# A change to a kernel

A Trainium2 kernel in raw Bass for eight cores. Each change is traced through the code before it is run; then its result is given, and at the end why.

## The inputs

From the reference program:

~~~python
kernel_name = 'mk_hybrid_d1_jaxref_1024_637ef4'
~~~

The reference program's inputs, by name, type and shape, before any split over the cores:

~~~text
L0_attn_a_x: float32 [4, 8192, 1024]
L0_attn_a_W_proj: float32 [4096, 1024]
L0_attn_a_A: float32 [1, 1, 1024]
L0_attn_a_Bp: float32 [1, 1024, 1]
L0_attn_a_D: float32 [1]
L0_attn_a_W_delta: float32 [1024, 1024]
L0_attn_a_b_delta: float32 [1024]
L0_attn_b_Wq: float32 [1024, 1024]
L0_attn_b_bq: float32 [1024]
L0_attn_b_Wk: float32 [1024, 1024]
L0_attn_b_bk: float32 [1024]
L0_attn_b_Wv: float32 [1024, 1024]
L0_attn_b_bv: float32 [1024]
L0_ffn_W: float32 [1024, 1024]
L0_ffn_b: float32 [1024]
L0_ffn_lora_down: float32 [4, 100]
L0_ffn_lora_up: float32 [50, 4]
L0_ffn_down_aux: float32 [100, 1024]
L0_ffn_up_aux: float32 [1024, 50]
~~~

## The kernel

This version passes the check below. Parts that the changes do not touch are left out, as marked.

~~~python
from contextlib import ExitStack
import numpy as np
import ml_dtypes
import concourse.bass as bass
import concourse.mybir as mybir
from concourse.bass_utils import run_bass_kernel_spmd
F32 = mybir.dt.float32
BF16 = mybir.dt.bfloat16
AX = mybir.AxisListType.X
AF = mybir.ActivationFunctionType
ALU = mybir.AluOpType
NT = 64
NQ = 32
KR = 4
NS = KR * NQ
LAST = (KR - 1) * NQ
EPS = 1e-5
ISQ = 1.0 / 32.0
NXN = 12
FOLD_AT = {2: 1, 3: 3, 4: 3, 5: 3, 6: 3, 7: 3}
def folds_before(g):
    return sum(n for k, n in FOLD_AT.items() if k < g)
CHUNK = (0, 2, 1, 3)
def chunk_piece(r, q):
    if r == 0:
        return q - 14 if 14 <= q < 30 else None
    a, b = q * 10 // 16, (q + 1) * 10 // 16
    return a if b > a and a < 16 else None
class Arena:
    def __init__(self, nc, at):
        self.nc, self.at = nc, at
    def new(self, name, shape, dt):
        size = int(np.prod(shape[1:])) * (2 if dt == BF16 else 4)
        t = self.nc.alloc_sbuf_tensor_at(name, shape, dt, offset=self.at)
        self.at += (size + 31) // 32 * 32
        return t
def landed(e, sems, i):
    n = len(sems)
    e.wait_ge(sems[i % n], 16 * (i // n + 1))
def out_rows(h):
    return np.concatenate([np.arange(128 * i + 64 * h, 128 * i + 64 * h + 64) for i in range(NT)])
def build():
    nc = bass.Bass("TRN2", target_bir_lowering=False)
    def dram_in(n, s, dt=F32):
        return nc.dram_tensor(n, s, dt, kind="ExternalInput").ap()
    def scratch(n, s, dt=F32):
        return nc.dram_tensor(n, s, dt, kind="Internal").ap()
# ... lines 48 to 54 left out
    rows_d = dram_in("rows", [5, 1024])
# ... lines 56 to 61 left out
    out_d = nc.dram_tensor("out", [4096, 1024], F32, kind="ExternalOutput").ap()
# ... lines 63 to 95 left out
    bf_bc = base.new("bf_bc", [128, 1024], F32)
# ... lines 97 to 100 left out
    A1_bc = z1.new("A1_bc", [128, 1024], F32)
    bd_bc = z1.new("bd_bc", [128, 1024], F32)
# ... lines 103 to 106 left out
    R2 = z2.new("R2", [128, 1024], F32)
    BC = z2.new("BC", [128, 1024], F32)
# ... lines 109 to 112 left out
    st = Arena(nc, stage_at)
    stg = [st.new(f"stg{p}", [128, 1024], F32) for p in range(3)]
    prod = nc.alloc_sbuf_tensor_at("prod", [128, 3712], F32, offset=stage_at)
    xn_at = p1.at
# ... lines 117 to 136 left out
    D_ = [p2.new(f"dl{p}", [128, 1024], F32) for p in range(2)]
    p2_at, p2.at = p2.at, xn_at
    s2 = Arena(nc, stage_at)
    E_ = [s2.new(f"ea{p}", [128, 1024], F32) for p in range(2)]
# ... lines 141 to 145 left out
    x2 = [p2.new(f"x2_{p}", [128, 1024], F32) for p in range(2)]
    xn3b = [p2.new(f"xn3b{p}", [128, 1024], BF16) for p in range(2)]
    assert p2.at <= wc_at, (p2.at, wc_at)
    p2b = Arena(nc, p2_at)
    xn2b = p2b.new("xn2b", [128, 1024], BF16)
    xn2T = [p2b.new(f"xn2T{p}", [128, 8, 128], BF16) for p in range(2)]
    sq3 = p2b.new("sq3", [128, 1024], BF16)
    Cs = p2b.new("Cs", [128, 1024], F32)
    assert p2b.at <= xn_at
    p2c = Arena(nc, wc_at)
    Wq = p2c.new("Wq", [128, 8, 1024], BF16)
    Wk = p2c.new("Wk", [128, 8, 1024], BF16)
    M = nc.alloc_sbuf_tensor_at("M", [128, 8, 1024], BF16, offset=zone1)
    qa = Arena(nc, zone1 + 16384)
    qo0 = qa.new("qo0", [128, 4, 8, 128], BF16)
    xqT = [qa.new(f"xqT{p}", [128, 8, 512], BF16) for p in range(2)]
    qo = [qo0, qa.new("qo1", [128, 4, 8, 128], BF16)]
    bkB = qa.new("bkB", [128, 8, 128], BF16)
    ch = [Arena(nc, zone2), Arena(nc, zone1)]
    KT = [ch[p].new(f"KT{p}", [128, 16, 8, 128], BF16) for p in range(2)]
    V = [ch[p].new(f"V{p}", [128, 16, 1024], BF16) for p in range(2)]
# ... lines 167 to 169 left out
    P = [at.new(f"P{p}", [128, 2048], BF16) for p in range(2)]
    PT = [at.new(f"PT{p}", [128, 16, 128], BF16) for p in range(2)]
# ... lines 172 to 178 left out
    WvT = lr.new("WvT", [128, 8, 1024], BF16)
    x2l = [lr.new(f"x2l{p}", [128, 1024], F32) for p in range(2)]
    x3 = [lr.new(f"x3_{p}", [128, 1024], F32) for p in range(2)]
# ... lines 182 to 184 left out
    znT = [lr.new(f"znT{p}", [128, 8, 128], BF16) for p in range(2)]
# ... lines 186 to 188 left out
    END = max(at.at, over1, p2c.at)
    assert END <= 229368, (END, at.at, over1, p2c.at)
    def banks(*named):
        with ExitStack() as st:
            return [st.enter_context(nc.psum_tensor(n, [128, 512 * k], F32)) for n, k in named]
# ... lines 194 to 200 left out
    PS, PV, EP = banks(("PS", 4), ("PV", 2), ("EP", 2))
    S = nc.alloc_semaphore
    def ring(n, k):
        return [S(f"{n}{p}") for p in range(k)]
    cb_ld, cf_ld, row_ld, eps_v = S("cb_ld"), S("cf_ld"), S("row_ld"), S("eps_v")
    lora_ld = S("lora_ld")
    stg_ld = ring("stg_ld", 3)
    stg_p = S("stg_p")
# ... lines 209 to 211 left out
    bs1_v, mv1_v, r1_s, nm1_v, xn1_s = S("bs1_v"), S("mv1_v"), S("r1_s"), S("nm1_v"), S("xn1_s")
    g02_mm, g35_mm = S("g02_mm"), S("g35_mm")
    ra_mm, rb_mm, rc_mm, ra_v, rb_v, rc_v = (S(n) for n in ("ra_mm", "rb_mm", "rc_mm", "ra_v", "rb_v", "rc_v"))
    f_mm, f_cp, r1a_s = S("f_mm"), S("f_cp"), S("r1a_s")
    srow_cp, scol_mm, scol_v, shl_v = S("srow_cp"), S("scol_mm"), S("scol_v"), S("shl_v")
    row_v, prod_v, rsum_v, diag_v = S("row_v"), S("prod_v"), S("rsum_v"), S("diag_v")
# ... lines 218 to 236 left out
    s_mm, mx_v, mm_v, nbk_v, nb_v, al_s, ex_s, l_v = (S(n) for n in (
        "s_mm", "mx_v", "mm_v", "nbk_v", "nb_v", "al_s", "ex_s", "l_v"))
    rl_v, alp_v = S("rl_v"), S("alp_v")
    PT_ld = ring("PT_ld", 2)
    pv_mm, z_v = S("pv_mm"), S("z_v")
    z_st, zl_ld = ring("z_st", 2), ring("zl_ld", 2)
    zp_p, znT_ld = S("zp_p"), ring("znT_ld", 2)
    wv_mm, x2l_ld, x2b_p, x3_v = S("wv_mm"), ring("x2l_ld", 2), S("x2b_p"), S("x3_v")
    bs4_v, mv4_v, r4a_s, r4b_s, nm4_v, xn4_s = (S(n) for n in ("bs4_v", "mv4_v", "r4a_s", "r4b_s", "nm4_v", "xn4_s"))
    xn4T_ld = ring("xn4T_ld", 2)
    x3f_p, f2_mm, ot_v = S("x3f_p"), S("f2_mm"), S("ot_v")
    o_st = ring("o_st", 2)
    def product(t, out, lhs, rhs, sem):
        for h in range(2):
            for k in range(8):
                ins = t.matmul(out[:, h * 512:(h + 1) * 512], lhs(k), rhs(k, h), start=(k == 0), stop=(k == 7))
        ins.then_inc(sem, 1)
    def halves(w):
        return lambda k, h: w[:, k, h * 512:(h + 1) * 512]
    def ffn_out(q):
        return EP[:, :] if q < NQ - 5 else PS[:, 0:1024]
    def tensor_lora_down(t):
        t.wait_ge(lora_ld, 64)
        for h in range(2):
            ins = t.matmul(LoA[0:4, h * 512:(h + 1) * 512], ldT[:, :], da_sb[:, h * 512:(h + 1) * 512],
                           start=True, stop=True)
        ins.then_inc(lora_mm, 1)
    def tensor_lora_up(t):
        t.wait_ge(lora_cp, 1)
        for h in range(2):
            ins = t.matmul(LoB[0:50, h * 512:(h + 1) * 512], luT[:, :], t1[:, h * 512:(h + 1) * 512],
                           start=True, stop=True)
        ins.then_inc(lora_mm, 1)
    def tensor_lora_block(t, m):
        lo_ps = (LoA, LoB)[m % 2]
        t.wait_ge(lora_cp, 2)
        if m >= 2 and m % 2 == 0:
            t.wait_ge(lora_cp, 2 + m // 2)
        if m >= 2 and m % 2 == 1:
            t.wait_ge(lora_v, m // 2)
        for h in range(2):
            ins = t.matmul(lo_ps[:, h * 512:(h + 1) * 512], t2[:, m * 128:(m + 1) * 128],
                           uaT[:, h * 512:(h + 1) * 512], start=True, stop=True)
        ins.then_inc(lora_mm, 1)
    def tensor_pass1(t):
        t.wait_ge(cb_ld, 16)
        fold = 0
        def block(ps, c0, n, i, row, col, first, last):
            xn = xn1[i % NXN]
            return t.matmul(ps[:, c0:c0 + n], xn[:, row * 128:(row + 1) * 128], xn[:, col * 128:col * 128 + n],
                            start=first, stop=last)
        def rows_0_1(i):
            t.wait_ge(xn1_s, i + 1)
            xn = xn1[i % NXN]
            block(G0, 0, 512, i, 0, 0, i == 0, i == NT - 1)
            block(G1, 0, 512, i, 0, 4, i == 0, i == NT - 1)
            block(G2, 0, 512, i, 1, 1, i == 0, i == NT - 1)
            t.matmul(Srow[0:2, :], half0, xn[:, 0:512], start=(i == 0), stop=False)
            return t.matmul(Srow[0:2, :], half1, xn[:, 512:1024], start=False, stop=(i == NT - 1))
        def rows_2_4(i):
            block(G3, 0, 512, i, 2, 2, i == 0, i == NT - 1)
            block(G4, 0, 512, i, 3, 3, i == 0, i == NT - 1)
            return block(G5, 0, 512, i, 4, 4, i == 0, i == NT - 1)
        def rotating(g, parts, sem):
            for row, col, c0, n in parts:
                for i in range(8 * g, 8 * g + 8):
                    ins = block(rot, c0, n, i, row, col, i == 8 * g, i == 8 * g + 7)
            ins.then_inc(sem, 1)
        def fold_half(u):
            m, h = u // 2, u % 2
            if u == 0:
                t.wait_ge(stg_p, 16)
            for k in range(8):
                ins = t.matmul(rot[:, :], Wp0[:, k, m * 128:(m + 1) * 128], WdT[:, k, h * 512:(h + 1) * 512],
                               start=(k == 0), stop=(k == 7))
            ins.then_inc(f_mm, 1)
        for g in range(8):
            nf = FOLD_AT.get(g, 0)
# ... lines 315 to 365 left out
    def column_sum(t):
        t.wait_ge(srow_cp, 1)
        t.wait_ge(cf_ld, 16)
        for j in range(4):
            ins = t.matmul(Srow[:, 2 * j:2 * j + 2], s_row[:, j * 128:(j + 1) * 128], sel2, start=True, stop=True)
        ins.then_inc(scol_mm, 1)
    def tensor_sums(t):
        t.wait_ge(shl_v, 2)
        t.wait_ge(row_v, 1)
        t.wait_ge(prod_v, 3)
        for h in range(2):
            for j, s_ in enumerate((s_hi, s_lo)):
                for k in range(8):
                    ins = t.matmul(PCs[:, h * 512:(h + 1) * 512], s_[:, k, :], WcT[:, k, h * 512:(h + 1) * 512],
                                   start=(j == 0 and k == 0), stop=(j == 1 and k == 7))
        ins.then_inc(cs_mm, 1)
    PRODS = []
# ... lines 383 to 403 left out
    def tensor_delta(t, i):
        landed(t, xnT_ld, i)
        if i == 0:
            t.wait_ge(prod_v, 5)
            t.wait_ge(row_v, 5)
            t.wait_ge(f_cp, 16)
        elif i == 1:
            t.wait_ge(zb_v, 1)
        else:
            t.wait_ge(cs_v, i - 1)
        product(t, PZ, lambda k: xnT[i % 5][:, k, :], halves(W_dd), z_mm)
    def tensor_total(t, i):
        t.wait_ge(g_v, i + 1)
        t.wait_ge(zb_v, min(i + 2, NT))
        for h in range(2):
            ins = t.matmul(PZ[:, h * 512:(h + 1) * 512], ones_b, g_[i % 2][:, h * 512:(h + 1) * 512],
                           start=True, stop=True)
        ins.then_inc(c_mm, 1)
    def tensor_y(t, i):
        if i == 0:
            t.wait_ge(stg_p, 48)
            t.wait_ge(rc_v, 8)
            t.wait_ge(prod_v, 6)
# ... lines 427 to 438 left out
    def tensor_ffn(t, i):
        landed(t, xn2T_ld, i)
        if i == 0:
            t.wait_ge(r2_v, 1)
        else:
            t.wait_ge(x2_v, i)
        product(t, PF, lambda k: xn2T[i % 2][:, k, :], halves(W_eff), ff_mm)
# ... lines 446 to 453 left out
        elif u in (10, 11):
# ... lines 455 to 499 left out
    def queries(t, v, ps):
        j, e = v // 8, v % 8
        if e == 0:
            t.wait_ge(xqT_ld[j % 2], 64 * (j // 2 + 1))
        for k in range(8):
            ins = t.matmul(ps, M[:, k, e * 128:(e + 1) * 128], xqT[j % 2][:, k, :], start=(k == 0), stop=(k == 7))
        ins.then_inc(q_mm, 1)
    def tensor_attention(t):
        def scores(m):
            r, q = m // NQ, m % NQ
            if m < 3:
                t.wait_ge(q_cp, 8)
                lhs = qo[0][:, m, :, :]
            else:
                landed(t, qT_ld, m - 3)
                lhs = qT[m % 3]
            if q == 0:
                t.wait_ge(KT_ld[r % 2], 256 * (r // 2 + 1))
            if m == 0:
                t.wait_ge(c2_v, 1)
                t.wait_ge(s0_v, 1)
                t.wait_ge(ccol_v, 2)
            else:
                t.wait_ge(ex_s, m)
            for b in range(4):
                for c in range(8):
                    ins = t.matmul(PS[:, b * 512:(b + 1) * 512], lhs[:, c, :],
                                   KT[r % 2][:, 4 * b:4 * b + 4, c, :], start=(c == 0), stop=(c == 7))
                ins.then_inc(s_mm, 1)
        def values(n):
            r, q = n // NQ, n % NQ
            landed(t, PT_ld, n)
            if q == 0:
                t.wait_ge(V_ld[r % 2], 256 * (r // 2 + 1))
            if n == 0:
                t.wait_ge(q_cp, 8)
            else:
                t.wait_ge(z_v, n)
            for j in range(16):
                for h in range(2):
                    ins = t.matmul(PV[:, h * 512:(h + 1) * 512], PT[n % 2][:, j, :],
                                   V[r % 2][:, j, h * 512:(h + 1) * 512], start=(j == 0), stop=(j == 15))
            ins.then_inc(pv_mm, 1)
        def project(q):
            landed(t, znT_ld, q)
            if q == 0:
                t.wait_ge(wv_ld, 128)
            if q >= 2:
                t.wait_ge(ot_v, min(q - 1, NQ - 5))
                t.wait_ge(x3_v, q)
            elif q == 1:
                t.wait_ge(x3_v, 1)
            product(t, EP, lambda k: znT[q % 2][:, k, :], halves(WvT), wv_mm)
        def ffn(q):
            landed(t, xn4T_ld, q)
            if q < NQ - 5:
                t.wait_ge(x3_v, q + 2)
            else:
                t.wait_ge(ex_s, NS)
            if q > 0:
                t.wait_ge(ot_v, q)
            product(t, ffn_out(q), lambda k: xn4T[q % 2][:, k, :], halves(W_eff), f2_mm)
        for n in range(-2, NS + 3):
            if n + 2 < NS:
                scores(n + 2)
            if n < 12:
                for v in range(16 + 4 * n, 20 + 4 * n):
                    if v < 10:
                        t.wait_ge(q_cp, 8)
                    else:
                        t.wait_ge(q_cp, v - 1)
                    queries(t, v, EP[:, (v % 2) * 512:(v % 2) * 512 + 512])
            if n - 3 >= LAST:
                ffn(n - 3 - LAST)
            if 0 <= n < NS:
                values(n)
            if LAST <= n - 1 < NS:
                project(n - 1 - LAST)
    def stats(v, src, st, bs_v, done, out, out_v):
        v.bn_stats(st[:, 0:6], src[:, 0:512]).then_inc(bs_v, 1)
        v.bn_stats(st[:, 6:12], src[:, 512:1024]).then_inc(bs_v, 1)
        v.wait_ge(bs_v, done)
        v.bn_aggr(out, st[:, :]).then_inc(out_v, 1)
    def vector_pass1(v):
        v.memset(s_eps[:, :], EPS).then_inc(eps_v, 1)
        v.memset(rp[:, :, :], 0.0).then_inc(eps_v, 1)
        def add_rot(g, j, mm, sem):
            v.wait_ge(mm, g + 1)
            if g == 0:
                v.tensor_copy(racc[:, j, :], rot[:, :]).then_inc(sem, 1)
            else:
                v.wait_ge(sem, g)
                v.tensor_add(racc[:, j, :], racc[:, j, :], rot[:, :]).then_inc(sem, 1)
        for b in range(NT // 2):
            for i in (2 * b, 2 * b + 1):
                landed(v, x_ld, i)
                stats(v, xr[i % 6], bst[i % 4], bs1_v, 2 * i + 2, mv1[:, i, :], mv1_v)
            if b >= 4 and b % 4 == 0:
                add_rot(b // 4 - 1, 0, ra_mm, ra_v)
            if b >= 5 and b % 4 == 1:
                add_rot(b // 4 - 1, 1, rb_mm, rb_v)
            if b >= 6 and b % 4 == 2:
                add_rot(b // 4 - 1, 2, rc_mm, rc_v)
            v.wait_ge(r1_s, 2 * b + 2)
            v.scalar_tensor_tensor(nm1[:, 2 * b:2 * b + 2], mv1[:, 2 * b:2 * b + 2, 0], -1.0, r1[:, 2 * b:2 * b + 2],
                                   ALU.mult, ALU.mult).then_inc(nm1_v, 2)
            if b == 3:
                for m in (1, 3, 5, 7):
                    v.wait_ge(lora_mm, 3 + m)
                    v.tensor_copy(W_eff[:, m, :], LoB[:, :]).then_inc(lora_v, 1)
        def row_part(j, src, a, b, n):
            v.wait_ge(row_v, j)
            v.scalar_tensor_tensor(junk1[:, 0:n], src, 1.0, WcN[:, a, b * 128:b * 128 + n], ALU.mult, ALU.mult,
                                   accum_out=rp[:, a, ROWS_OF[a]:ROWS_OF[a] + 1]).then_inc(row_v, 1)
            ROWS_OF[a] += 1
        def product_part(j, src, a):
            at_, first, n = PRODS[j]
            v.tensor_mul(prod[:, at_:at_ + n], src, WcT[:, a, first:first + n]).then_inc(prod_v, 1)
        ROWS_OF = [0] * 8
        v.wait_ge(stg_p, 48)
        v.wait_ge(g02_mm, 1)
        v.wait_ge(eps_v, 2)
        add_rot(7, 0, ra_mm, ra_v)
        product_part(0, G0[:, :], 0)
        product_part(1, G1[:, :], 0)
        product_part(2, G2[:, 128:512], 1)
        row_part(0, G2[:, :], 1, 1, 512)
        v.wait_ge(scol_mm, 1)
        v.tensor_copy(scol[:, 0:4], Srow[:, 0:8:2]).then_inc(scol_v, 1)
        v.tensor_copy(scol[:, 4:8], Srow[:, 1:8:2]).then_inc(scol_v, 1)
        v.wait_ge(scol_v, 2)
        v.tensor_copy(s_hi[:, :, :], scol[:, :].to_broadcast([128, 8, 128])).then_inc(shl_v, 1)
        v.wait_ge(shl_v, 1)
        v.tensor_sub(s_lo[:, :, :], scol[:, :].to_broadcast([128, 8, 128]), s_hi[:, :, :]).then_inc(shl_v, 1)
        add_rot(7, 1, rb_mm, rb_v)
        row_part(1, G0[:, 128:512], 0, 1, 384)
# ... lines 636 to 663 left out
    def vector_tables(v):
        v.wait_ge(row_ld, 80)
        v.wait_ge(cs_mm, 1)
        v.tensor_mul(BCp[:, :], BC[:, :], PCs[:, :]).then_inc(bc_v, 1)
        v.wait_ge(uc_mm, 1)
        v.tensor_mul(R2[:, :], R2[:, :], PU[:, :]).then_inc(r2_v, 1)
    def vector_pass2(v):
        def x2_add(i):
            v.wait_ge(ff_mm, i + 1)
            v.wait_ge(x1b_p, i + 1)
            if i >= 2:
                if i - 2 < NT:
                    landed(v, x2_st, i - 2)
                v.wait_ge(xn3_s, i - 1)
            m = mv3[i % 2]
            v.scalar_tensor_tensor(x2[i % 2][:, :], PF[:, :], 1.0, x1b[i % 2][:, :], ALU.mult, ALU.add,
                                   accum_out=m[:, 0:1]).then_inc(x2_v, 1)
        def mean3(i):
            m = mv3[i % 2]
            v.wait_ge(x2_v, i + 1)
            v.scalar_tensor_tensor(m[:, 4:5], m[:, 0:1], -1.0 / 1048576.0, m[:, 0:1], ALU.mult,
                                   ALU.mult).then_inc(m3_v, 1)
            v.wait_ge(m3_v, i + 1)
            v.tensor_scalar_add(m[:, 4:5], m[:, 4:5], EPS).then_inc(e3_v, 1)
        def scaled(i):
            v.wait_ge(dl_s, i + 1)
            if i == 0:
                v.wait_ge(bc_v, 1)
            if i >= 2:
                v.wait_ge(y_mm, i - 1)
                v.wait_ge(c_mm, i - 1)
            v.tensor_mul(g_[i % 2][:, :], D_[i % 2][:, :], BCp[:, :]).then_inc(g_v, 1)
        def x1_add(i):
            v.wait_ge(y_mm, i + 1)
            v.wait_ge(u_p, i + 1)
            if i >= 2:
                v.wait_ge(xn2_s, i - 1)
                v.wait_ge(x1b_p, i - 1)
            v.tensor_add(x1[i % 2][:, :], PY[:, :], E_[i % 2][:, :]).then_inc(x1_v, 1)
        def running(i):
            landed(v, x_ld, NT + i)
            if i == 0:
                v.tensor_copy(u1b[:, :], xr[(NT + i) % 6][:, :]).then_inc(u1_v, 1)
            else:
                v.wait_ge(cs_v, i)
                v.wait_ge(u_p, i)
                v.tensor_add(u1b[:, :], Cs[:, :], xr[(NT + i) % 6][:, :]).then_inc(u1_v, 1)
        def carry(i):
            v.wait_ge(c_mm, i + 1)
            if i == 0:
                v.tensor_copy(Cs[:, :], PZ[:, :]).then_inc(cs_v, 1)
            else:
                v.tensor_add(Cs[:, :], Cs[:, :], PZ[:, :]).then_inc(cs_v, 1)
        def stats2(i):
            v.wait_ge(x1_v, i + 1)
            stats(v, x1[i % 2], bst[2 + i % 2], bs2_v, 2 * i + 2, mv2[i % 2][:, 0:2], mv2_v)
        def delta_in(i):
            v.wait_ge(z_mm, i + 1)
            if i >= 2:
                v.wait_ge(da_p, i - 1)
            v.tensor_add(D_[i % 2][:, :], PZ[:, :], bd_bc[:, :]).then_inc(zb_v, 1)
        def prepare_qk():
            v.tensor_copy(bqh[:, :, 0], bqT).then_inc(bq_v, 1)
            v.wait_ge(bq_v, 1)
            v.tensor_sub(bqh[:, :, 1], bqT, bqh[:, :, 0]).then_inc(bq_v, 1)
            v.tensor_mul(dotb[:, 0:8], bqT, bkT).then_inc(dot_v, 1)
            v.wait_ge(dot_v, 1)
            v.reduce_sum(dotb[:, 8:9], dotb[:, 0:8], AX).then_inc(dot_v, 1)
# ... lines 732 to 752 left out
    def vector_queries(v):
        v.tensor_copy(bkB[:, :, :], bkT.to_broadcast([128, 8, 128])).then_inc(bk_v, 1)
        v.wait_ge(c_done, 1)
        v.tensor_copy(c_col[:, :], Pc[:, 0:16:2]).then_inc(ccol_v, 1)
        v.wait_ge(ccol_v, 1)
        v.tensor_add(c_col[:, :], c_col[:, :], Pc[:, 1:16:2]).then_inc(ccol_v, 1)
        v.wait_ge(c2_done, 1)
        v.tensor_copy(c2b[:, :], Pc2[:, :]).then_inc(c2_v, 1)
        v.wait_ge(s0_mm, 1)
        v.tensor_scalar_mul(dotb[:, 9:10], Ps0[:, 0:1], ISQ).then_inc(s0_v, 1)
        v.wait_ge(c2_v, 1)
        v.wait_ge(s0_v, 1)
    def vector_attention(v):
        def key_bias(q):
            landed(v, xo_ld, q)
            if q > 0:
                v.wait_ge(kq_v, q)
            v.scalar_tensor_tensor(junk2[:, :], xo[q % 2][:, :], ISQ, c2b[:, :], ALU.mult, ALU.mult,
                                   accum_out=kap[:, q:q + 1]).then_inc(kq_v, 1)
            v.wait_ge(kq_v, q + 1)
            v.tensor_scalar_add(kap[:, q:q + 1], kap[:, q:q + 1], dotb[:, 9:10]).then_inc(kap_v, 1)
        def queries_out(u):
            j, e = u // 8, u % 8
            v.wait_ge(q_mm, u + 1)
            if e == 0 and j >= 2:
                landed(v, q_st, j - 2)
            v.tensor_scalar_add(qo[j % 2][:, :, e, :], EP[:, (u % 2) * 512:(u % 2) * 512 + 512],
                                c_col[:, e:e + 1]).then_inc(q_cp, 1)
        def maxima(m, h):
            v.wait_ge(s_mm, 4 * m + 2 * h + 2)
            v.reduce_max(mxs[:, m % 4, h:h + 1], PS[:, h * 1024:(h + 1) * 1024], AX).then_inc(mx_v, 1)
        def bias(m):
            r, q, ms = m // NQ, m % NQ, mxs[:, m % 4, :]
# ... lines 786 to 794 left out
            else:
                v.wait_ge(nb_v, m - NQ + 1)
                v.scalar_tensor_tensor(nb[r % 2][:, q:q + 1], ms[:, 2:3], -ISQ, nb[(r - 1) % 2][:, q:q + 1],
                                       ALU.mult, ALU.min).then_inc(nb_v, 1)
        def normalizer(m):
            r, q, c = m // NQ, m % NQ, m % 4
            if r == 0:
                return
            v.wait_ge(ex_s, m + 1)
            v.wait_ge(al_s, m - NQ + 1)
            if r > 1:
                v.wait_ge(l_v, m - 2 * NQ + 1)
            v.scalar_tensor_tensor(l_run[:, q:q + 1], l_run[:, q:q + 1], al[:, c:c + 1], ls[:, c:c + 1],
                                   ALU.mult, ALU.add).then_inc(l_v, 1)
            if r == KR - 1:
                v.wait_ge(l_v, m - NQ + 1)
                v.reciprocal(rl[:, c:c + 1], l_run[:, q:q + 1]).then_inc(rl_v, 1)
                v.wait_ge(rl_v, q + 1)
                v.tensor_mul(alp[:, c:c + 1], al[:, c:c + 1], rl[:, c:c + 1]).then_inc(alp_v, 1)
        def sums(n):
            r, p = n // NQ, n % 2
            v.wait_ge(pv_mm, n + 1)
            if r == KR - 1:
                q = n - LAST
                v.wait_ge(zp_p, q + 1)
                if q >= 2:
                    landed(v, znT_ld, q - 2)
                v.scalar_tensor_tensor(zn[p][:, :], PV[:, :], rl[:, n % 4:n % 4 + 1], zl[p][:, :], ALU.mult,
                                       ALU.add).then_inc(z_v, 1)
                return
            if n >= 2:
                landed(v, z_st, n - 2)
            if r == 0:
                v.tensor_copy(zs[p][:, :], PV[:, :]).then_inc(z_v, 1)
            else:
                landed(v, zl_ld, n - NQ)
                v.scalar_tensor_tensor(zs[p][:, :], zl[p][:, :], al[:, n % 4:n % 4 + 1], PV[:, :], ALU.mult,
                                       ALU.add).then_inc(z_v, 1)
        def x3_add(q):
            v.wait_ge(wv_mm, q + 1)
            v.wait_ge(x2b_p, q + 1)
            if q >= 2:
                v.wait_ge(xn4_s, q - 1)
                v.wait_ge(x3f_p, q - 1)
            v.tensor_add(x3[q % 2][:, :], EP[:, :], x2l[q % 2][:, :]).then_inc(x3_v, 1)
            v.wait_ge(x3_v, q + 1)
            stats(v, x3[q % 2], bst[q % 2], bs4_v, 2 * q + 2, mv4[q % 2][:, 0:2], mv4_v)
        def shift4(q):
            v.wait_ge(r4b_s, q + 1)
            m = mv4[q % 2]
            v.scalar_tensor_tensor(m[:, 3:4], m[:, 0:1], -1.0, m[:, 2:3], ALU.mult, ALU.mult).then_inc(nm4_v, 1)
        def out_add(q):
            v.wait_ge(f2_mm, q + 1)
            v.wait_ge(x3f_p, q + 1)
            if q >= 2:
                landed(v, o_st, q - 2)
            v.tensor_add(ot[q % 2][:, :], ffn_out(q), x3f[q % 2][:, :]).then_inc(ot_v, 1)
        key_bias(0)
        for n in range(-2, NS + 4):
            if 0 <= n - 1 < LAST:
                sums(n - 1)
            if LAST <= n - 2 < NS:
                x3_add(n - 2 - LAST)
            if n + 2 < NS:
                maxima(n + 2, 0)
            if LAST <= n - 2 < NS:
                shift4(n - 2 - LAST)
            if n + 2 < NS:
                maxima(n + 2, 1)
                bias(n + 2)
            if n < 12:
                for u in range(16 + 4 * n, 20 + 4 * n):
                    queries_out(u)
            if n + 3 < NQ:
                key_bias(n + 3)
            if LAST <= n - 3 < NS:
                out_add(n - 3 - LAST)
            if n + 2 < NS:
                normalizer(n + 2)
            if LAST <= n < NS:
                sums(n)
    def inv_std(s, src, out, sem_a, sem_b, count, inc):
        s.activation(out, src, AF.Ln, bias=s_eps[:, :]).then_inc(sem_a, inc)
        s.wait_ge(sem_a, count)
        s.activation(out, out, AF.Exp, scale=-0.5).then_inc(sem_b, inc)
    def scalar_pass1(s):
        s.preload_act_table_set("natural_log_exp_and_others")
        s.wait_ge(eps_v, 1)
        def fold_copy(u):
            m, h = u // 2, u % 2
            s.wait_ge(f_mm, u + 1)
            s.copy(W_dd[:, m, h * 512:(h + 1) * 512], rot[:, :]).then_inc(f_cp, 1)
        fold = 0
        for b in range(NT // 2 + 4):
            if b < NT // 2:
# ... lines 890 to 892 left out
                for i in (2 * b, 2 * b + 1):
                    if i >= NXN:
                        s.wait_ge(rc_mm, (i - NXN) // 8 + 1)
                    s.activation(xn1[i % NXN][:, :], xr[i % 6][:, :], AF.Identity, bias=nm1[:, i:i + 1],
                                 scale=r1[:, i:i + 1]).then_inc(xn1_s, 1)
            if b == 1:
                s.wait_ge(lora_mm, 1)
# ... lines 900 to 921 left out
        def normal1(i):
            landed(s, x_ld, NT + i)
            if i >= 1:
                landed(s, xnT_ld, i - 1)
            s.activation(xnb[:, :], xr[(NT + i) % 6][:, :], AF.Identity, bias=nm1[:, i:i + 1],
                         scale=r1[:, i:i + 1]).then_inc(xnb_s, 1)
        def softplus(i):
            s.wait_ge(zb_v, i + 1)
            s.activation(D_[i % 2][:, :], D_[i % 2][:, :], AF.Exp).then_inc(e_s, 1)
            s.wait_ge(e_s, i + 1)
            s.activation(D_[i % 2][:, :], D_[i % 2][:, :], AF.Ln, bias=1.0).then_inc(dl_s, 1)
        def decay(i):
            s.wait_ge(da_p, i + 1)
            s.activation(E_[i % 2][:, :], E_[i % 2][:, :], AF.Exp).then_inc(ea_s, 1)
        def normal2(i):
            s.wait_ge(mv2_v, i + 1)
            m = mv2[i % 2]
            s.activation(m[:, 3:4], m[:, 0:1], AF.Identity, scale=-1.0).then_inc(n2_s, 1)
            inv_std(s, m[:, 1:2], m[:, 2:3], r2a_s, r2b_s, i + 1, 1)
            s.wait_ge(r2b_s, i + 1)
            s.activation(m[:, 4:5], m[:, 3:4], AF.Identity, scale=m[:, 2:3]).then_inc(n2_s, 1)
            s.wait_ge(n2_s, 2 * i + 2)
            if i >= 1:
                landed(s, xn2T_ld, i - 1)
            s.activation(xn2b[:, :], x1[i % 2][:, :], AF.Identity, bias=m[:, 4:5],
                         scale=m[:, 2:3]).then_inc(xn2_s, 1)
        def square3(i):
            m = mv3[i % 2]
            s.wait_ge(x2_v, i + 1)
            if i >= 1:
                s.wait_ge(q3_s, i)
            s.activation(sq3[:, :], x2[i % 2][:, :], AF.Square, accum_out=m[:, 1:2]).then_inc(q3_s, 1)
            s.activation(m[:, 3:4], m[:, 0:1], AF.Identity, scale=-1.0 / 1024.0).then_inc(n3_s, 1)
        def rstd3(i):
            m = mv3[i % 2]
            s.wait_ge(q3_s, i + 1)
            s.wait_ge(e3_v, i + 1)
            s.activation(m[:, 2:3], m[:, 1:2], AF.Ln, bias=m[:, 4:5], scale=1.0 / 1024.0).then_inc(r3a_s, 1)
            s.wait_ge(r3a_s, i + 1)
            s.activation(m[:, 2:3], m[:, 2:3], AF.Exp, scale=-0.5).then_inc(r3b_s, 1)
            s.wait_ge(r3b_s, i + 1)
            s.activation(m[:, 5:6], m[:, 3:4], AF.Identity, scale=m[:, 2:3]).then_inc(n3_s, 1)
        def normal3(i):
            s.wait_ge(n3_s, 2 * i + 2)
            m = mv3[i % 2]
            if i >= 2:
                s.wait_ge(xn3_st[i % 2], 32 * (i // 2))
            s.activation(xn3b[i % 2][:, :], x2[i % 2][:, :], AF.Identity, bias=m[:, 5:6],
                         scale=m[:, 2:3]).then_inc(xn3_s, 1)
        def fold_qk_copy(u):
            m, h = u // 2, u % 2
            s.wait_ge(m_mm, u + 1)
            ps = Mq[u % 2] if u < 8 else Mq[u % 4]
            s.copy(M[:, m, h * 512:(h + 1) * 512], ps[:, :]).then_inc(m_cp, 1)
# ... lines 976 to 994 left out
    def scalar_queries(s):
        s.wait_ge(ccol_v, 2)
        for e in range(8):
            s.wait_ge(q_mm, e + 1)
            s.activation(qo[0][:, :, e, :], Mq[e % 4][:, :], AF.Identity, bias=c_col[:, e:e + 1],
                         scale=1.0).then_inc(q_cp, 1)
    def scalar_attention(s):
        def probs(m):
            r, q, c = m // NQ, m % NQ, m % 4
            s.wait_ge(nb_v, m + 1)
            if r > 0:
                s.activation(al[:, c:c + 1], nb[(r - 1) % 2][:, q:q + 1], AF.Exp, bias=nb[r % 2][:, q:q + 1],
                             scale=-1.0).then_inc(al_s, 1)
            if m >= 2:
                landed(s, PT_ld, m - 2)
            acc = l_run[:, q:q + 1] if r == 0 else ls[:, c:c + 1]
            s.activation(P[m % 2][:, :], PS[:, :], AF.Exp, bias=nb[r % 2][:, q:q + 1], scale=ISQ,
                         accum_out=acc).then_inc(ex_s, 1)
        def normal4(q):
            s.wait_ge(mv4_v, q + 1)
            m = mv4[q % 2]
            inv_std(s, m[:, 1:2], m[:, 2:3], r4a_s, r4b_s, q + 1, 1)
            s.wait_ge(nm4_v, q + 1)
            if q >= 2:
                landed(s, xn4T_ld, q - 2)
            s.activation(xn4[q % 2][:, :], x3[q % 2][:, :], AF.Identity, bias=m[:, 3:4],
                         scale=m[:, 2:3]).then_inc(xn4_s, 1)
        for n in range(-2, NS + 2):
            if LAST <= n - 2 < NS:
                normal4(n - 2 - LAST)
            if n + 2 < NS:
                probs(n + 2)
    def rows_of(w_d, k0, k1):
        return w_d[k0 * 128:k1 * 128, :].rearrange("(k p) c -> p k c", p=128)
    def gpsimd_pass1(g):
        for out, src in ((ldT, ldT_d), (da_sb, da_d), (luT, luT_d), (uaT, uaT_d)):
            g.dma_start(out=out[:, :], in_=src[:, :]).then_inc(lora_ld, 16)
        def ask(u):
            src = (wp0_d, wdT_d, wcT_d, wcN_d, wT_d, wrT_d)[u // 8]
            k = u % 8
            if u >= 3:
                g.wait_ge(stg_p, u - 2)
            g.dma_start(out=stg[u % 3][:, :], in_=src[k * 128:(k + 1) * 128, :]).then_inc(stg_ld[u % 3], 16)
        def take(u):
            k = u % 8
            if u == 16:
                g.wait_ge(lora_mm, 10)
            if u == 32:
                g.wait_ge(lora_cp, 6)
                g.wait_ge(lora_v, 4)
                g.wait_ge(cf_ld, 16)
            landed(g, stg_ld, u)
            st = stg[u % 3]
            if u < 32:
                g.tensor_copy((Wp0, WdT, WcT, WcN)[u // 8][:, k, :], st[:, :]).then_inc(stg_p, 1)
            elif u < 40:
                g.tensor_add(W_eff[:, k, :], W_eff[:, k, :], st[:, :]).then_inc(stg_p, 1)
            else:
                g.tensor_scalar_mul(WrT[:, k, :], st[:, :], Dcol).then_inc(stg_p, 1)
        g.wait_ge(xn1_s, 2)
        for u in range(48):
            ask(u)
            if u >= 2:
                take(u - 2)
        take(46)
        take(47)
    def gpsimd_pass2(g):
        def decay_in(i):
            g.wait_ge(dl_s, i + 1)
            if i >= 2:
                g.wait_ge(x1_v, i - 1)
            g.tensor_mul(E_[i % 2][:, :], D_[i % 2][:, :], A1_bc[:, :]).then_inc(da_p, 1)
        def x1_bias(i):
            g.wait_ge(x1_v, i + 1)
            if i >= 2:
                g.wait_ge(x2_v, i - 1)
            g.tensor_add(x1b[i % 2][:, :], x1[i % 2][:, :], bf_bc[:, :]).then_inc(x1b_p, 1)
        def decay_out(i):
            g.wait_ge(ea_s, i + 1)
            if i == 0:
                g.wait_ge(r2_v, 1)
            g.tensor_mul(E_[i % 2][:, :], E_[i % 2][:, :], R2[:, :]).then_inc(t_p, 1)
        def with_x(i):
            g.wait_ge(u1_v, i + 1)
            g.wait_ge(t_p, i + 1)
            g.tensor_add(E_[i % 2][:, :], E_[i % 2][:, :], u1b[:, :]).then_inc(u_p, 1)
        for n in range(-3, NT):
            if n + 3 < NT:
                if n == -3:
                    g.wait_ge(uc_mm, 1)
                    g.wait_ge(row_ld, 80)
                g.wait_ge(u1_v, n + 4)
                decay_in(n + 3)
            if 0 <= n + 1 < NT:
                x1_bias(n + 1)
            if n + 3 < NT:
                decay_out(n + 3)
                with_x(n + 3)
            if 4 <= n < 20:
                k = (n - 4) // 2
                w, w_d = ((Wq, wq_d), (Wk, wk_d))[n % 2]
                g.dma_start(out=w[:, k, :], in_=w_d[k * 128:(k + 1) * 128, :]).then_inc(wqk_ld, 16)
    def load_v(g, c, j):
        g.dma_start(out=V[c % 2][:, j, :], in_=sc_xn3[16 * CHUNK[c] + j, :, :]).then_inc(V_ld[c % 2], 16)
    def store_q(g, j):
        g.wait_ge(q_cp, 8 * (j + 1))
        g.dma_start(out=sc_qT[4 * j:4 * j + 4, :, :].rearrange("a p c -> p a c"),
                    in_=qo[j % 2][:, :, :, :]).then_inc(q_st[j % 2], 16)
    def load_xo(g, q):
        if q >= 2:
            g.wait_ge(kq_v, q - 1)
        g.dma_start(out=xo[q % 2][:, :], in_=sc_xn3[q, :, :]).then_inc(xo_ld[q % 2], 16)
    def load_qT(g, m):
        if m >= 6:
            g.wait_ge(s_mm, 4 * (m - 2))
        if m < NQ and (m == 3 or m % 4 == 0):
            landed(g, q_st, m // 4)
        g.dma_start(out=qT[m % 3][:, :, :], in_=sc_qT[m % NQ, :, :]).then_inc(qT_ld[m % 3], 16)
    def gpsimd_queries(g):
# ... lines 1114 to 1123 left out
        load_qT(g, 3)
        g.dma_start(out=bv_bc[:, :], in_=rows_d[4:5, :].to_broadcast([128, 1024])).then_inc(bv_ld, 16)
    def gpsimd_attention(g):
        def x2_load(q):
            if q >= 2:
                g.wait_ge(x3_v, q - 1)
            if q == 0:
                g.wait_ge(pv_mm, LAST)
                for p in range(2):
                    g.wait_ge(x2_st[p], 16 * NT // 2)
            g.dma_start(out=x2l[q % 2][:, :], in_=sc_x2[q, :, :]).then_inc(x2l_ld[q % 2], 16)
        for n in range(-2, NS + 4):
            r, q = n // NQ, n % NQ
# ... lines 1137 to 1143 left out
            if -1 <= n < 12 and n % 2 == 1:
                store_q(g, 2 + n // 2)
            if NQ <= n + 1 < NS:
                if n + 1 == NQ:
                    g.wait_ge(kq_v, NQ)
                g.wait_ge(z_v, n)
                landed(g, z_st, n + 1 - NQ)
                g.dma_start(out=zl[(n + 1) % 2][:, :], in_=sc_z[(n + 1) % NQ, :, :]).then_inc(zl_ld[(n + 1) % 2], 16)
            if 0 <= n < LAST and chunk_piece(r, q) is not None:
                if chunk_piece(r, q) == 0 and r == 0:
                    g.wait_ge(q_cp, 64)
                    for p in range(2):
                        g.wait_ge(q_st[p], 64)
                elif chunk_piece(r, q) == 0:
                    g.wait_ge(pv_mm, NQ * r)
                load_v(g, r + 1, chunk_piece(r, q))
            if n == LAST:
                g.wait_ge(pv_mm, LAST)
                for k in range(8):
                    g.dma_start(out=WvT[:, k, :], in_=wvT_d[k * 128:(k + 1) * 128, :]).then_inc(wv_ld, 16)
            if LAST <= n < NS:
                x2_load(n - LAST)
                g.wait_ge(alp_v, n - LAST + 1)
                landed(g, zl_ld, n - NQ)
                g.tensor_scalar_mul(zl[n % 2][:, :], zl[n % 2][:, :], alp[:, n % 4:n % 4 + 1]).then_inc(zp_p, 1)
                if n == LAST:
                    g.wait_ge(bv_ld, 16)
                landed(g, x2l_ld, n - LAST)
                g.tensor_add(x2l[n % 2][:, :], x2l[n % 2][:, :], bv_bc[:, :]).then_inc(x2b_p, 1)
            if LAST <= n - 3 < NS:
                k = n - 3 - LAST
                g.wait_ge(ot_v, k + 1)
                g.dma_start(out=out_d[k * 128:(k + 1) * 128, :], in_=ot[k % 2][:, :]).then_inc(o_st[k % 2], 16)
            if LAST <= n - 2 < NS:
                k = n - 2 - LAST
                g.wait_ge(x3_v, k + 1)
                if k >= 2:
                    g.wait_ge(ot_v, k - 1)
                g.tensor_add(x3f[k % 2][:, :], x3[k % 2][:, :], bf_bc[:, :]).then_inc(x3f_p, 1)
        for p in range(2):
            g.wait_ge(o_st[p], 16 * NQ // 2)
    def load_x(y, l):
        if 6 <= l < NT + 6:
            y.wait_ge(xn1_s, l - 5)
        elif l >= NT + 6:
            y.wait_ge(u1_v, l - NT - 5)
        i = l % NT
        y.dma_start(out=xr[l % 6][:, :], in_=x_d[i * 128:(i + 1) * 128, :]).then_inc(x_ld[l % 6], 16)
    def sync_pass1(y):
        load_x(y, 0)
        load_x(y, 1)
        y.dma_start(out=cb[:, :], in_=cb_d[:, :]).then_inc(cb_ld, 16)
        for l in range(2, 6):
            load_x(y, l)
        y.dma_start(out=cf[:, :], in_=cf_d[:, :]).then_inc(cf_ld, 16)
        for l in range(6, NT):
            load_x(y, l)
            if 20 <= l < 25:
                dst, r = ((A1_bc, 0), (R2, 1), (BC, 1), (bd_bc, 2), (bf_bc, 3))[l - 20]
                y.dma_start(out=dst[:, :], in_=rows_d[r:r + 1, :].to_broadcast([128, 1024])).then_inc(row_ld, 16)
    def sync_pass2(y):
        def flip1(i):
            y.wait_ge(xnb_s, i + 1)
            if i == 0:
                y.wait_ge(f_mm, 16)
            if i >= 5:
                y.wait_ge(y_mm, i - 4)
            y.dma_start_transpose(out=xnT[i % 5][:, :, :], in_=xnb[:, :]).then_inc(xnT_ld[0], 16)
        def flip2(i):
            y.wait_ge(xn2_s, i + 1)
            if i >= 2:
                y.wait_ge(ff_mm, i - 1)
            y.dma_start_transpose(out=xn2T[i % 2][:, :, :], in_=xn2b[:, :]).then_inc(xn2T_ld[0], 16)
        for l in range(NT, NT + 6):
            load_x(y, l)
        for n in range(-6, NT + 1):
            if n >= 1:
                i = n - 1
                y.wait_ge(x2_v, i + 1)
                y.dma_start(out=sc_x2[i // 2, 64 * (i % 2):64 * (i % 2) + 64, :],
                            in_=x2[i % 2][0:64, :]).then_inc(x2_st[i % 2], 16)
            if n + 6 < NT:
                flip1(n + 6)
            if 0 <= n + 3 and n + 9 < NT:
                load_x(y, NT + n + 9)
            if n >= 1:
                i = n - 1
                y.wait_ge(xn3_s, i + 1)
                for h in range(2):
                    y.dma_start(out=sc_xn3[32 * h + i // 2, 64 * (i % 2):64 * (i % 2) + 64, :],
                                in_=xn3b[i % 2][64 * h:64 * h + 64, :]).then_inc(xn3_st[i % 2], 16)
            if 0 <= n + 2 < NT:
                flip2(n + 2)
            if n in (NT - 7, NT - 5):
                j = (n - NT + 7) // 2
                y.wait_ge(u1_v, NT - 4 + 2 * j)
                for p in range(2):
                    y.wait_ge(xn3_st[p], 32 * 4 * (j + 1))
            if NT - 7 <= n < NT - 3:
                for i in range(2):
                    flip_query(y, (n - NT + 7) // 2, 2 * ((n - NT + 7) % 2) + i)
            if n == NT - 2:
                y.wait_ge(y_mm, NT)
                y.wait_ge(t_p, NT)
                for p in range(2):
                    y.wait_ge(xn3_st[p], 32 * 16)
            for j in {NT - 2: range(0, 5), NT - 1: range(5, 11), NT: range(11, 16)}.get(n, ()):
                flip_keys(y, 0, j)
    def flip_keys(y, c, j):
        y.dma_start_transpose(out=KT[c % 2][:, j, :, :],
                              in_=sc_xn3[16 * CHUNK[c] + j, :, :]).then_inc(KT_ld[c % 2], 16)
    def flip_query(y, j, i):
        y.dma_start_transpose(out=xqT[j % 2][:, :, i * 128:(i + 1) * 128],
                              in_=sc_xn3[4 * j + i, :, :]).then_inc(xqT_ld[j % 2], 16)
    def flip_queries(y, j):
        y.wait_ge(q_mm, 8 * (j - 1))
        for i in range(4):
            flip_query(y, j, i)
    def sync_queries(y):
        flip_queries(y, 2)
    def sync_attention(y):
        def flip_p(n):
            y.wait_ge(ex_s, n + 1)
            if n >= 2:
                y.wait_ge(pv_mm, n - 1)
            y.dma_start_transpose(out=PT[n % 2][:, :, :], in_=P[n % 2][:, :]).then_inc(PT_ld[n % 2], 16)
        def flip_xn4(q):
            y.wait_ge(xn4_s, q + 1)
            if q >= 2:
                y.wait_ge(f2_mm, q - 1)
            y.dma_start_transpose(out=xn4T[q % 2][:, :, :], in_=xn4[q % 2][:, :]).then_inc(xn4T_ld[q % 2], 16)
        def flip_z(q):
            y.wait_ge(z_v, LAST + q + 1)
            if q >= 2:
                y.wait_ge(wv_mm, q - 1)
            y.dma_start_transpose(out=znT[q % 2][:, :, :], in_=zn[q % 2][:, :]).then_inc(znT_ld[q % 2], 16)
        for n in range(-1, NS + 2):
            if n + 1 < NS:
                flip_p(n + 1)
            if n in (0, 2, 4, 6, 8):
                flip_queries(y, n // 2 + 3)
            r, q = n // NQ, n % NQ
            if 0 <= n < LAST and chunk_piece(r, q) is not None:
                if chunk_piece(r, q) == 0 and r == 0:
                    y.wait_ge(q_cp, 64)
                    for p in range(2):
                        y.wait_ge(q_st[p], 64)
                elif chunk_piece(r, q) == 0:
                    y.wait_ge(s_mm, 4 * NQ * r)
                flip_keys(y, r + 1, chunk_piece(r, q))
            if LAST <= n - 2 < NS:
                flip_xn4(n - 2 - LAST)
            if LAST <= n < NS:
                flip_z(n - LAST)
    with nc.Block() as blk:
        @blk.tensor
        def _(t):
            tensor_pass1(t)
            tensor_sums(t)
            tensor_pass2(t)
            tensor_queries(t)
            tensor_attention(t)
        @blk.vector
        def _(v):
            vector_pass1(v)
            vector_pass2(v)
            vector_queries(v)
            vector_attention(v)
        @blk.scalar
        def _(s):
            scalar_pass1(s)
            scalar_pass2(s)
            scalar_queries(s)
            scalar_attention(s)
        @blk.gpsimd
        def _(g):
            gpsimd_pass1(g)
            gpsimd_pass2(g)
            gpsimd_queries(g)
            gpsimd_attention(g)
        @blk.sync
        def _(y):
            sync_pass1(y)
            sync_pass2(y)
            sync_queries(y)
            sync_attention(y)
            for p in range(2):
                y.wait_ge(o_st[p], 16 * NQ // 2)
# ... lines 1332 to 1335 left out
    def arr(n):
        return np.asarray(inputs[n], f32)
# ... lines 1338 to 1371 left out
def kernel(**inputs):
    in_maps = make_inmaps(inputs)
    nc = build()
    res = run_bass_kernel_spmd(nc, in_maps, core_ids=list(range(8)))
    out = np.empty((4, 8192, 1024), np.float32)
    for c in range(8):
        out[c // 2, out_rows(c % 2)] = np.asarray(res.results[c]["out"], np.float32)
    return out
~~~

## The check

Each version is built for the chip and then run in the instruction-level simulator with its race detector on. The run must end, and the outputs must be finite and agree with the reference within bounds. A version can fail by a data race, a semaphore race, a deadlock, NaN or inf, wrong values, a read of memory that it has not written, or a refusal by the build. The simulator fills memory that was never written with NaN and refuses most reads of bytes that still belong to an earlier tile. The race detector takes semaphore waits and drains, with what follows from them, as order. Queue order serves between TensorE's matmuls and transposes, except in the row-tile case below; on another engine it does not order a compute instruction's write after an earlier compute instruction's read, whatever the distance. It also counts as data races, when nothing orders them, two engines on one PSUM bank and 32-partition quadrant, reads included; two matmuls from different row tiles of one tiling mode into one bank and quadrant; and two Pool instructions in which different Q7 cores both read or both write the same 16 partitions, the cores being counted from each operand's start partition. A wait on an engine's compute instruction covers its earlier compute instructions. Most reads of SBUF or PSUM bytes last written under another tensor's name are refused, padding included.

## Change 1, to the kernel above

~~~diff
--- before.py
+++ after.py
@@ -254,7 +254,9 @@
     def halves(w):
         return lambda k, h: w[:, k, h * 512:(h + 1) * 512]
     def ffn_out(q):
-        return EP[:, :] if q < NQ - 5 else PS[:, 0:1024]
+        return EP[:, :] if q < NQ - 5 or q == NQ - 2 else PS[:, 0:1024]
+    def wv_out(q):
+        return EP[:, :] if q < NQ - 1 else PS[:, 1024:2048]
     def tensor_lora_down(t):
         t.wait_ge(lora_ld, 64)
         for h in range(2):
@@ -544,22 +546,28 @@
             landed(t, znT_ld, q)
             if q == 0:
                 t.wait_ge(wv_ld, 128)
-            if q >= 2:
+            if q == NQ - 1:
+                t.wait_ge(ex_s, NS)
+            elif q >= 2:
                 t.wait_ge(ot_v, min(q - 1, NQ - 5))
                 t.wait_ge(x3_v, q)
             elif q == 1:
                 t.wait_ge(x3_v, 1)
-            product(t, EP, lambda k: znT[q % 2][:, k, :], halves(WvT), wv_mm)
+            product(t, wv_out(q), lambda k: znT[q % 2][:, k, :], halves(WvT), wv_mm)
         def ffn(q):
             landed(t, xn4T_ld, q)
             if q < NQ - 5:
                 t.wait_ge(x3_v, q + 2)
+            elif q == NQ - 2:
+                t.wait_ge(x3_v, NQ - 1)
             else:
                 t.wait_ge(ex_s, NS)
-            if q > 0:
+            if 0 < q < NQ - 2:
                 t.wait_ge(ot_v, q)
+            elif q == NQ - 1:
+                t.wait_ge(ot_v, q - 1)
             product(t, ffn_out(q), lambda k: xn4T[q % 2][:, k, :], halves(W_eff), f2_mm)
-        for n in range(-2, NS + 3):
+        for n in range(-2, NS - 1):
             if n + 2 < NS:
                 scores(n + 2)
             if n < 12:
@@ -569,12 +577,24 @@
                     else:
                         t.wait_ge(q_cp, v - 1)
                     queries(t, v, EP[:, (v % 2) * 512:(v % 2) * 512 + 512])
+            if n == NS - 2:
+                break
             if n - 3 >= LAST:
                 ffn(n - 3 - LAST)
             if 0 <= n < NS:
                 values(n)
             if LAST <= n - 1 < NS:
                 project(n - 1 - LAST)
+        values(NS - 2)
+        ffn(NQ - 5)
+        values(NS - 1)
+        project(NQ - 3)
+        ffn(NQ - 4)
+        project(NQ - 2)
+        project(NQ - 1)
+        ffn(NQ - 3)
+        ffn(NQ - 2)
+        ffn(NQ - 1)
     def stats(v, src, st, bs_v, done, out, out_v):
         v.bn_stats(st[:, 0:6], src[:, 0:512]).then_inc(bs_v, 1)
         v.bn_stats(st[:, 6:12], src[:, 512:1024]).then_inc(bs_v, 1)
@@ -616,7 +636,7 @@
             at_, first, n = PRODS[j]
             v.tensor_mul(prod[:, at_:at_ + n], src, WcT[:, a, first:first + n]).then_inc(prod_v, 1)
         ROWS_OF = [0] * 8
-        v.wait_ge(stg_p, 48)
+        v.wait_ge(stg_p, 32)
         v.wait_ge(g02_mm, 1)
         v.wait_ge(eps_v, 2)
         add_rot(7, 0, ra_mm, ra_v)
@@ -836,7 +856,7 @@
             if q >= 2:
                 v.wait_ge(xn4_s, q - 1)
                 v.wait_ge(x3f_p, q - 1)
-            v.tensor_add(x3[q % 2][:, :], EP[:, :], x2l[q % 2][:, :]).then_inc(x3_v, 1)
+            v.tensor_add(x3[q % 2][:, :], wv_out(q), x2l[q % 2][:, :]).then_inc(x3_v, 1)
             v.wait_ge(x3_v, q + 1)
             stats(v, x3[q % 2], bst[q % 2], bs4_v, 2 * q + 2, mv4[q % 2][:, 0:2], mv4_v)
         def shift4(q):
@@ -873,6 +893,19 @@
                 normalizer(n + 2)
             if LAST <= n < NS:
                 sums(n)
+            if n == NS - 2:
+                break
+        sums(NS - 1)
+        x3_add(NQ - 3)
+        shift4(NQ - 3)
+        out_add(NQ - 4)
+        x3_add(NQ - 2)
+        shift4(NQ - 2)
+        x3_add(NQ - 1)
+        shift4(NQ - 1)
+        out_add(NQ - 3)
+        out_add(NQ - 2)
+        out_add(NQ - 1)
     def inv_std(s, src, out, sem_a, sem_b, count, inc):
         s.activation(out, src, AF.Ln, bias=s_eps[:, :]).then_inc(sem_a, inc)
         s.wait_ge(sem_a, count)
@@ -1030,6 +1063,7 @@
         for out, src in ((ldT, ldT_d), (da_sb, da_d), (luT, luT_d), (uaT, uaT_d)):
             g.dma_start(out=out[:, :], in_=src[:, :]).then_inc(lora_ld, 16)
         def ask(u):
+            g.wait_ge(xn1_s, u + 4 if u < 16 else min(20 + (u - 16) * 7 // 4, NT - 2) if u < 40 else NT)
             src = (wp0_d, wdT_d, wcT_d, wcN_d, wT_d, wrT_d)[u // 8]
             k = u % 8
             if u >= 3:
@@ -1051,7 +1085,6 @@
                 g.tensor_add(W_eff[:, k, :], W_eff[:, k, :], st[:, :]).then_inc(stg_p, 1)
             else:
                 g.tensor_scalar_mul(WrT[:, k, :], st[:, :], Dcol).then_inc(stg_p, 1)
-        g.wait_ge(xn1_s, 2)
         for u in range(48):
             ask(u)
             if u >= 2:
@@ -1162,10 +1195,13 @@
                 for k in range(8):
                     g.dma_start(out=WvT[:, k, :], in_=wvT_d[k * 128:(k + 1) * 128, :]).then_inc(wv_ld, 16)
             if LAST <= n < NS:
-                x2_load(n - LAST)
+                if n < NS - 1:
+                    x2_load(n - LAST)
                 g.wait_ge(alp_v, n - LAST + 1)
                 landed(g, zl_ld, n - NQ)
                 g.tensor_scalar_mul(zl[n % 2][:, :], zl[n % 2][:, :], alp[:, n % 4:n % 4 + 1]).then_inc(zp_p, 1)
+                if n == NS - 1:
+                    x2_load(NQ - 1)
                 if n == LAST:
                     g.wait_ge(bv_ld, 16)
                 landed(g, x2l_ld, n - LAST)
@@ -1198,9 +1234,6 @@
         y.dma_start(out=cf[:, :], in_=cf_d[:, :]).then_inc(cf_ld, 16)
         for l in range(6, NT):
             load_x(y, l)
-            if 20 <= l < 25:
-                dst, r = ((A1_bc, 0), (R2, 1), (BC, 1), (bd_bc, 2), (bf_bc, 3))[l - 20]
-                y.dma_start(out=dst[:, :], in_=rows_d[r:r + 1, :].to_broadcast([128, 1024])).then_inc(row_ld, 16)
     def sync_pass2(y):
         def flip1(i):
             y.wait_ge(xnb_s, i + 1)
@@ -1216,6 +1249,9 @@
             y.dma_start_transpose(out=xn2T[i % 2][:, :, :], in_=xn2b[:, :]).then_inc(xn2T_ld[0], 16)
         for l in range(NT, NT + 6):
             load_x(y, l)
+            if l == NT + 1:
+                for dst, r in ((bd_bc, 2), (BC, 1), (A1_bc, 0), (R2, 1), (bf_bc, 3)):
+                    y.dma_start(out=dst[:, :], in_=rows_d[r:r + 1, :].to_broadcast([128, 1024])).then_inc(row_ld, 16)
         for n in range(-6, NT + 1):
             if n >= 1:
                 i = n - 1
@@ -1291,9 +1327,11 @@
                 elif chunk_piece(r, q) == 0:
                     y.wait_ge(s_mm, 4 * NQ * r)
                 flip_keys(y, r + 1, chunk_piece(r, q))
+            if n == NS - 1:
+                flip_z(NQ - 1)
             if LAST <= n - 2 < NS:
                 flip_xn4(n - 2 - LAST)
-            if LAST <= n < NS:
+            if LAST <= n < NS - 1:
                 flip_z(n - LAST)
     with nc.Block() as blk:
         @blk.tensor
~~~

### Trace

1. Hunks in order.
- `ffn_out`: q = 30 moves to EP; new `wv_out` puts q = 31 in `PS[:, 1024:2048]`.
- `project`/`ffn`: waits on ex_s, x3_v and ot_v altered for q = 30 and 31; output through `wv_out`.
- `tensor_attention`: loop ends at n = 126 with a break, then a hand-written tail.
- `vector_pass1`: `v.wait_ge(stg_p, 48)` becomes 32; it stands before writes of `prod` and reads of WcT/WcN.
- `x3_add` reads `wv_out(q)`; `vector_attention` gets a break at n = 126 and a tail.
- `gpsimd_pass1`: `ask` gains an xn1_s wait per u; `g.wait_ge(xn1_s, 2)` goes.
- `gpsimd_attention`: `x2_load(31)` moves behind the zl multiply.
- `sync_pass1`/`sync_pass2`: the five row loads (row_ld, bd_bc, BC, A1_bc, R2, bf_bc) move after `load_x(65)`.
- `sync_attention`: `flip_z(31)` moves before `flip_xn4(29)`.

2. PSUM of the tail. PS has four banks: `PS[:, 0:1024]` is its banks 0-1, `PS[:, 1024:2048]` banks 2-3. Does `project(31)` overwrite scores still being read? It waits `ex_s, NS` = 128, so `probs(127)` has read all of PS; that waited nb_v 128, behind vector's maxima. `x3_add(31)` reads banks 2-3 under wv_mm 32, while `ffn(29)` and `out_add(28)` use banks 0-1. Closed by `t.wait_ge(ex_s, NS)`.

3. EP in the tail. `ffn(26)` and `project(28)` are issued at n = 125, `project(28)` under ot_v 27. Then project(29) waits x3_v 29, project(30) waits x3_v 30, and ffn(30) waits x3_v 31, meaning `x3_add(30)` has read EP. No later `project` writes EP. PS low: ffn(27) waits ex_s 128, ffn(28) ot_v 28, ffn(29) ot_v 29, ffn(31) ot_v 30, which is `out_add(29)`, the last reader before it. Dropping ot_v from ffn(30) is harmless, as its bank pair was last read by x3_add(30).

4. Does the reordered tail deadlock?
- PE: values(126) wants z_v 126 (vector n = 125); ffn(27) wants xn4T 27 and ot_v 27; values(127) wants z_v 127.
- Vector n = 126: x3_add(28) (wv_mm 29 from PE n = 125), shift4(28), out_add(27) (f2_mm 28 from ffn(27)), sums(126). The next is sums(127): pv_mm 128, zp_p 32, znT 29.
- Pool n = 127: the zl multiply gives zp_p 32 before `x2_load(31)` waits x3_v 30. In the old place that load would wait on x3_add(29), now behind sums(127): a cycle, avoided by the move.
- Sync n = 127: flip_z(31) needs z_v 128 and wv_mm 30 (project(29), which needs x3_v 29). Then flip_xn4(29), 30 and 31.
- Vector later: x3_add(29), shift4(29), out_add(28) (f2_mm 29), x3_add(30), x3_add(31) (wv_mm 32, x3f_p 30 from Pool n = 127), out_add(29..31). Pool's store k = 29 waits ot_v 30, and x3f(30) follows it; out_add(30) comes after both.
No cycle appears.

5. SBUF slots in the tail. `x3_add(31)` overwrites x3[1], last read by normal4(29) and x3f(29): xn4_s 30 and x3f_p 30 are waited. Its bst[1] was read by bn_aggr(29), ordered by shift4(29)'s r4b_s 30. `sums(127)` writes zn[1] after znT_ld for 29 landed. x2l[1] is reloaded after x3_v 30. All close at those waits.

6. The pacing of `ask`. u = 0 waits xn1_s 4, u = 15 waits 19, u = 17 waits 20 + 7//4 = 21, u = 39 waits 60, u ≥ 40 waits 64. The first fold needs stg_p 16, so take(15), behind ask(17): xn1_s 21. Index 20 needs rc_mm (20-12)//8+1 = 2, group 1, before the fold of group 2. No cycle from the printed lines.

7. The row loads. Of the printed readers, `vector_tables` and Pool's n = -3 trip both wait row_ld 80 = 5 × 16. The order of the calls inside `vector_pass2` is left out, so its first `delta_in` is not judged here. The bytes were already reserved for these names from l = 20 on, and the later write lands inside that same lifetime.

8. Now the lowered stg_p wait. At 32, takes u = 0..31 are done, so Wp0, WdT, WcT and WcN are complete: the operand reads of `product_part` and `row_part` are covered. Does the old 48 guard anything else? The output is `prod[:, at_:at_ + n]`, and
`prod = nc.alloc_sbuf_tensor_at("prod", [128, 3712], F32, offset=stage_at)`
while `st = Arena(nc, stage_at)` gives `stg = [st.new(f"stg{p}", [128, 1024], F32) for p in range(3)]`. So stg0..stg2 lie at stage_at + 0, 4096 and 8192 up to 12288 bytes, and prod covers 0..14848: the same bytes for columns 0..3071.

9. Who uses stg after stg_p 32? `ask(u)` for u = 32..47 sends DMAs into `stg[u % 3]`, and take(32..47) reads it for W_eff and WrT. Only stg_p 33..48 marks those reads. Vector, after stg_p 32, waits g02_mm 1, eps_v 2, and inside add_rot ra_mm 8 and ra_v 7.
- eps_v is vector's own.
- g02_mm and ra_mm come from `tensor_pass1`, whose printed stg_p wait is 16 (`if u == 0`). Part of that function is left out; no printed line there reaches 48, and `tensor_y` still asks `t.wait_ge(stg_p, 48)` much later.
- xn1_s 64 starts u = 40..47; it orders those loads after the activations, not before vector.
So nothing printed orders takes 33..47 before the product writes.

10. Could the unseen PRODS offsets dodge the overlap? Only 3712 − 3072 = 640 columns lie beyond stg. Parts 0, 1 and 2 need 512 + 512 + 384 = 1408. Off-diagonal blocks of an 8 × 8 upper triangle are 28, and block (0,0) in part 0 makes 29; 29 × 128 = 3712, exactly prod's width, so the parts look disjoint and fill it. At least two of the first three must touch stg.

11. Consequence: vector's `v.tensor_mul(prod...)` writes the bytes which a queued DMA writes and which Pool's `tensor_add`/`tensor_scalar_mul` reads. The DMA page of the Trainium skill gives only completion semaphores as order for DMA data, and engines are independent. Nor does the new pacing help: the last eight loads are deliberately held until xn1_s 64, so they run beside the end of pass 1. The unordered pair is in the code whatever the timing. A stg read after a prod write would also be a read under another name, but that depends on the schedule.

12. Weighing: the attention tail, its banks and its queue orders hold. The stg_p wait of 32 removes the only printed edge from the last sixteen staging chunks to `prod`. The forecast is a data race in SBUF between vector's product writes and the staging loads and Pool reads; a refused foreign read or wrong values are later forms of the same fault.

Verdict before the run: it fails with a data race (chance of passing: 5 in 100).

### Result

The version failed with a data race.

~~~text
RaceCondition: Single-core race (core 0)
WRITE(prod_94) without proper synchronization with prior op WRITE(stg0_91) that updates stg_ld0 to 224, but this WRITE only waited on stg_ld0 >= 176. The prior op is SDMA packets on SWDGE queue 0 (qPoolDynamic) engines 0,1,2,3,4,5,6,7,8,9,10,11,12,13,14,15 (#43 on engine 0).
Prior Instruction I-24928 :  PL DMACopy out=[dt.float32@stg0_91_set:[[1024, 128], [1, 1024]]] in=[dt.float32@wT_set+917504:[[1024, 128], [1, 1024]]] queue=qPoolDynamic mode=Copy oob_is_err=True cce_op=AluOpType.bypass single_packet=False ant_dge_precooked=False  update:S[stg_ld0]+=16
Current Instruction I-16475 : DVE TensorTensor out=[dt.float32@prod_94_set:[[3712, 128], [1, 512]]] in=[dt.float32@G0_set:[[512, 128], [1, 512]], dt.bfloat16@WcT_113_set:[[8192, 128], [1, 512]]] op=AluOpType.mult  update:S[prod_v]++1
~~~

## Trying a fix

Steps 8 to 11 found this: `stg_p` 32 covers `stg_ld0` only to 176, the load for u = 30. The prior DMA, `wT` at offset 917504, is u = 39, which brings `stg_ld0` to 224 and overlaps `prod` columns 0 to 511. The repair puts all 48 takes before the products.

~~~diff
--- before.py
+++ after.py
@@ -637,5 +637,5 @@
             v.tensor_mul(prod[:, at_:at_ + n], src, WcT[:, a, first:first + n]).then_inc(prod_v, 1)
         ROWS_OF = [0] * 8
-        v.wait_ge(stg_p, 32)
+        v.wait_ge(stg_p, 48)
         v.wait_ge(g02_mm, 1)
         v.wait_ge(eps_v, 2)
~~~

Count 48 follows every staging load and every Pool read of `stg`, so all writes of `prod` come later. The paced `ask` now has to finish before vector goes on: its last eight loads need `xn1_s` 64, whose shifts vector issued in the loop before this wait, so no cycle shows. The moved row loads, whose first reader may be in left-out lines, and the new attention tail remain the smaller risks that the first fault could hide. Chance of passing: 88 in 100.

The patched version passed the check.

The patched version passed, and was not run on a chip. Count 48 is the lowest that follows all staging loads and takes, so the patch cures the fault. It restores one line and gives up the earlier start of the products beside takes 32 to 47; the moved row loads, the pacing and the tail stay, none of them tested alone. Keeping that start would need `prod` or the late staging tiles placed apart, and the space for it rests on left-out lines.

## Why change 1 failed

A wait before a write must cover every earlier access of the bytes written that nothing else orders, not only the operands read. Before the change, `stg_p` 48 did both at once: Pool raises it only after the load has landed and the take has read the tile.

A chip could be harmed: the DMA page of the Trainium skill makes the completion semaphore the order for DMA data, so a late load could overwrite products, or a product could spoil staged weights. Whether the timing on a chip ever allows either was not tried.

The trace in hindsight. The forecast was right, by the real cause. Steps 8 and 9 decided it: the shared `stage_at` offset, and takes after the first 32 that the lowered count no longer covers. Step 9's "nothing printed orders takes 33..47" is short by one: after `stg_p` 32 the unordered takes are 32 to 47, marked by `stg_p` 33 to 48.

Recounted and sound: 640 columns beyond `stg`, 1408 for the first three parts, 29 × 128 = 3712. Step 10 guessed at the left-out PRODS; the message confirms that a product conflicts with a staging load. Steps 6, 7 and 9 leaned on left-out lines. The first result settles step 9's doubt about the left-out part of `tensor_pass1`, but says nothing of the attention tail. The patched version keeps that tail, the pacing and the row loads unchanged and passes, which bears out steps 2 to 7.

To carry over. When a wait count is lowered because the operands read are ready sooner, check also what it guarded at the output: list every buffer placed at the same offset and find which count marks its last load and read.
